# A change to a kernel

A Trainium2 kernel in raw Bass. Each change is traced through the code before it is run; then its result is given, and at the end why.

## The inputs

From the reference program:

~~~python
kernel_name = 'mk_vit_tower_postln_d1_tok_img256_r4_887709'
~~~

The reference program's inputs, by name, type and shape:

~~~text
x: float32 [4, 64, 128, 64]
L0_tok_W: float32 [64, 1152]
L0_attn_Wq: float32 [64, 64]
L0_attn_bq: float32 [64]
L0_attn_Wk: float32 [64, 64]
L0_attn_bk: float32 [64]
L0_attn_Wv: float32 [64, 64]
L0_attn_bv: float32 [64]
L0_ffn_Wq_pk: float32 [64, 512]
L0_ffn_pk_keys: float32 [2, 64, 8, 32]
L0_ffn_Wq: float32 [64, 512]
L0_ffn_keys_table: float32 [32768, 64]
L0_ffn_values_table: float32 [32768, 64]
L0_ffn_Wo: float32 [512, 64]
~~~

## The kernel

This version passes the check below.

~~~python
from contextlib import ExitStack
import concourse.bass as bass
from concourse import mybir
F32, F16, U32 = mybir.dt.float32, mybir.dt.float16, mybir.dt.uint32
ALU = mybir.AluOpType
ACT = mybir.ActivationFunctionType
AX_X = mybir.AxisListType.X
B, C, T, V = 4, 64, 128, 64
PATCH, STRIDE = 16, 8
N = T // STRIDE
S = V * N
P = 128
TPB = S // P
TILES = B * TPB
VT = P // N
D = 64
FREQS = PATCH // 2 + 1
H, NK, TOPK, DK = 8, 64, 16, 32
NKV = NK * NK
KV = 2 * D
SCALE = D ** -0.5
EPS = 1e-5
NEWTON = 3
NORM_STEPS = 4 + 3 * NEWTON
FRONT_STEPS = 3 + NORM_STEPS
ROUTE_STEPS = 17
NEG = -1e30
LOW = -3e38
SLOTS = 4
GROUP = 4
BLOCKS = [(0, 1, 16), (1, 1, 8), (2, 2, 5), (4, 4, 3), (8, 8, 1)]
CAND = sum(nr * nc_ for _, nr, nc_ in BLOCKS)
PLACES = -(-CAND // 8) * 8
MID = NKV // 2
def build(nc, x, w_tok, w_qkv, w_pk, keys, w_q, table, w_o, dft, ident_d, mask_d, iota_d, hbase_d, out):
    with ExitStack() as ctx:
        def sb(name, shape, dt=F32):
            return ctx.enter_context(nc.sbuf_tensor(name, shape, dt))
        def ps(name, shape):
            return ctx.enter_context(nc.psum_tensor(name, shape, F32))
        def sem(name):
            return ctx.enter_context(nc.semaphore(name))
        ident = sb("ident", [P, P])
        mask = sb("mask", [P, S - P + S])
        iota = sb("iota", [P, PLACES, TOPK], F16)
        hbase = sb("hbase", [P, H, TOPK])
        dftm = sb("dftm", [4 * FREQS, STRIDE])
        weff = sb("weff", [P, STRIDE, D])
        wqkv = sb("wqkv", [D + 1, 3, D])
        wpk = sb("wpk", [DK, 2 * H, D])
        keysT = sb("keysT", [DK, 2 * H, NK])
        msim = sb("msim", [D, 2 * H * NK])
        wffq = sb("wffq", [D, H * D])
        wo = sb("wo", [P, 4, D])
        k1T = sb("k1T", [D, S])
        v1 = sb("v1", [P, TPB, D])
        kT = sb("kT", [D, H, S])
        vs = sb("vs", [P, TPB, H, D])
        xin = sb("xin", [P, T * VT])
        hT = sb("hT", [D + 1, P])
        hn = sb("hn", [P, D])
        q1T = sb("q1T", [D, P])
        mask1 = sb("mask1", [P, S])
        mask2 = sb("mask2", [P, S])
        sm = sb("sm", [P, S])
        prob = sb("prob", [P, S])
        pT = sb("pT", [P, S])
        col = sb("col", [P, 16])
        y1 = sb("y1", [P, D])
        x1 = sb("x1", [P, D])
        x1c = sb("x1c", [P, D])
        x1T = sb("x1T", [D, P])
        sims = sb("sims", [P, 2, H, NK])
        rest = sb("rest", [P, 2, GROUP, NK])
        rs = sb("rs", [P, 2, GROUP, TOPK])
        ri = sb("ri", [P, 2, GROUP, TOPK], U32)
        code1 = sb("code1", [P, GROUP, TOPK])
        cs = sb("cs", [P, GROUP, CAND])
        cs2 = sb("cs2", [P, GROUP, CAND])
        cc = sb("cc", [P, GROUP, CAND])
        fs = sb("fs", [P, GROUP, TOPK])
        fd = sb("fd", [P, GROUP, TOPK])
        fe = sb("fe", [P, GROUP, TOPK])
        pos = sb("pos", [P, GROUP, TOPK], U32)
        posh = sb("posh", [P, GROUP, TOPK], F16)
        eq = sb("eq", [P, GROUP, PLACES, TOPK], F16)
        ccm = sb("ccm", [P, GROUP, PLACES, TOPK], F16)
        picked = sb("picked", [P, GROUP, TOPK])
        fsum = sb("fsum", [P, 2, GROUP])
        idx = sb("idx", [P, H, TOPK], U32)
        wgt = sb("wgt", [P, H, TOPK])
        G = sb("G", [P, SLOTS, TOPK, KV])
        wtok = G[0:4 * FREQS].rearrange("p s k (h c) -> p (s k) (h c)", c=C)
        kvn = sb("kvn", [P, KV])
        qT = sb("qT", [D, H, P])
        on = sb("on", [P, H * D])
        oT = sb("oT", [P, 4, P])
        col2 = [sb(f"col2_{i}", [P, 4]) for i in range(2)]
        colb = sb("colb", [P, 16])
        y2 = sb("y2", [P, D])
        yo = sb("yo", [P, D])
        psS = ps("psS", [P, S])
        psT = ps("psT", [P, S])
        psA = ps("psA", [P, 512])
        psK = ps("psK", [P, 512])
        psO = ps("psO", [P, 512])
        psF = ps("psF", [D, P])
        c_loaded = sem("c_loaded")
        zeroed = sem("zeroed")
        wtok_zeroed = sem("wtok_zeroed")
        prep_pe = sem("prep_pe")
        prep_act = sem("prep_act")
        x_loaded = sem("x_loaded")
        tok_done = sem("tok_done")
        hT_ready = sem("hT_ready")
        proj_done = sem("proj_done")
        qkv_ready = sem("qkv_ready")
        mask1_ready = sem("mask1_ready")
        mask2_ready = sem("mask2_ready")
        s1_done = sem("s1_done")
        s1_masked = sem("s1_masked")
        p1_ready = sem("p1_ready")
        p1T_done = sem("p1T_done")
        p1T_ready = sem("p1T_ready")
        pv1_done = sem("pv1_done")
        x1_ready = sem("x1_ready")
        x1T_done = sem("x1T_done")
        x1T_ready = sem("x1T_ready")
        sims_done = sem("sims_done")
        sims_ready = sem("sims_ready")
        fd_ready = sem("fd_ready")
        fe_ready = sem("fe_ready")
        routed = sem("routed")
        gathered = [sem(f"gathered{i}") for i in range(SLOTS)]
        weighted = sem("weighted")
        combined = sem("combined")
        kv_summed = sem("kv_summed")
        v_ready = sem("v_ready")
        kT_done = sem("kT_done")
        kT_ready = sem("kT_ready")
        qT_done = sem("qT_done")
        qT_ready = sem("qT_ready")
        s2_done = sem("s2_done")
        s2_masked = sem("s2_masked")
        p2_ready = sem("p2_ready")
        p2T_done = sem("p2T_done")
        p2T_ready = sem("p2T_ready")
        pv2_done = sem("pv2_done")
        o_ready = sem("o_ready")
        oT_done = sem("oT_done")
        oT_ready = sem("oT_ready")
        wo_done = sem("wo_done")
        y_ready = sem("y_ready")
        stored = sem("stored")
        yo_free = sem("yo_free")
        cc_ready = sem("cc_ready")
        ccm_ready = sem("ccm_ready")
        front_step = sem("front_step")
        route_step = sem("route_step")
        mix_step = sem("mix_step")
        scores_step = sem("scores_step")
        own_waits = sem("own_waits")
        back_step = sem("back_step")
        consts = [
            (ident[:], ident_d), (mask[:], mask_d), (iota[:].rearrange("p c k -> p (c k)"), iota_d),
            (hbase[:].rearrange("p h k -> p (h k)"), hbase_d), (dftm[:], dft),
            (wqkv[:], w_qkv), (wpk[:], w_pk), (keysT[:], keys), (wffq[:], w_q),
            (wo[:], w_o.rearrange("(c p) o -> p c o", p=P)),
        ]
        w_rows = w_tok.rearrange("o (r c) -> r o c", c=C)
        n_rows = 2 * FREQS
        block = ctx.enter_context(nc.Block())
        def tile_in_batch(t):
            return t % TPB
        def own(engine):
            engine.sem_inc(own_waits, 1)
        @block.sync
        def _(sp):
            def load_x(t):
                src = x[bass.ds(t, 1)].rearrange("o c s v -> (o c) s v")
                view = xin[:].rearrange("p (s v) -> p s v", v=VT)
                sp.dma_start(view[0:C], src).then_inc(x_loaded, 16)
                sp.dma_start(view[C:P, 0:T - STRIDE], src[:, STRIDE:T]).then_inc(x_loaded, 16)
                sp.dma_start(view[C:P, T - STRIDE:T],
                             src[:, T - 1:T].broadcast_to([C, STRIDE, VT])).then_inc(x_loaded, 16)
            load_x(0)
            sp.sem_inc(yo_free, 1)
            sp.wait_ge(wtok_zeroed, 1)
            sp.dma_start(wtok[0:n_rows, :, 0:C], w_rows).then_inc(c_loaded, 16)
            sp.dma_start(wtok[n_rows:2 * n_rows, :, C:P], w_rows).then_inc(c_loaded, 16)
            for dst, src in consts:
                sp.dma_start(dst, src).then_inc(c_loaded, 16)
            sp.wait_ge(tok_done, 1)
            load_x(1)
            def store(t):
                sp.wait_ge(y_ready, t + 1)
                own(sp)
                sp.dma_start(out[bass.ds(t, 1)].rearrange("o p d -> (o p) d"), yo[:]).then_inc(stored, 16)
                sp.wait_ge(stored, 16 * t + 16)
                sp.sem_inc(yo_free, 1)
            with sp.Fori(0, TILES - 2) as t:
                sp.wait_ge(tok_done, t + 2)
                own(sp)
                load_x(t + 2)
                store(t)
            store(TILES - 2)
            store(TILES - 1)
        @block.gpsimd
        def _(pool):
            nc.gpsimd.memset(vs[:], 0.0)
            nc.gpsimd.memset(kT[:], 0.0).then_inc(zeroed, 1)
            def gathers(t, first):
                for h in range(H):
                    if h % GROUP == 0:
                        pool.wait_ge(routed, 2 * t + h // GROUP + 1)
                    if not (first and h < SLOTS):
                        pool.wait_ge(combined, H * t + h - SLOTS + 1)
                    own(pool)
                    for k in range(TOPK):
                        pool.indirect_dma_start(
                            G[:, h % SLOTS, k, :], None, table,
                            bass.IndirectOffsetOnAxis(idx[:, h, k:k + 1], 0),
                        ).then_inc(gathered[h % SLOTS], 16)
            gathers(0, True)
            with pool.Fori(1, TILES) as t:
                gathers(t, False)
        @block.tensor
        def _(pe):
            def scores_T(done):
                for j in range(TPB):
                    last = pe.transpose(psT[:, j * P:(j + 1) * P], prob[:, j * P:(j + 1) * P], ident[:])
                last.then_inc(done, 1)
            pe.wait_ge(c_loaded, 16 * (2 + len(consts)))
            for o in range(D):
                pe.matmul(psS[:, o * STRIDE:(o + 1) * STRIDE], wtok[:, o, :], dftm[:], start=True, stop=True)
            for i in range(2 * H):
                last = pe.matmul(psT[0:D, i * NK:(i + 1) * NK], wpk[:, i, :], keysT[:, i, :], start=True, stop=True)
            last.then_inc(prep_pe, 1)
            pe.wait_ge(prep_act, 1)
            def front_tokens(t):
                pe.wait_ge(x_loaded, 48 * t + 48)
                xv = xin[:].rearrange("p (n s v) -> p s v n", s=STRIDE, v=VT)
                for s in range(STRIDE):
                    last = pe.matmul(psA[0:D, 0:P], weff[:, s, :], xv[:, s], start=(s == 0), stop=(s == STRIDE - 1))
                last.then_inc(tok_done, 1)
                pe.wait_ge(hT_ready, t + 1)
                pe.matmul(psA[0:D, 128:256], wqkv[:, 0, :], hT[:], start=True, stop=True)
                pe.matmul(psA[0:D, 256:384], wqkv[:, 1, :], hT[:], start=True, stop=True)
                pe.matmul(psA[:, 384:448], hT[:], wqkv[:, 2, :], start=True, stop=True)
                pe.transpose(psA[:, 448:512], hT[0:D, :], ident[0:D, 0:D]).then_inc(proj_done, 1)
            def front_attention(t):
                pe.wait_ge(qkv_ready, t + 1)
                for j in range(2):
                    last = pe.matmul(psS[:, j * 512:(j + 1) * 512], q1T[:], k1T[:, j * 512:(j + 1) * 512],
                                     start=True, stop=True)
                last.then_inc(s1_done, 1)
                pe.wait_ge(p1_ready, t + 1)
                scores_T(p1T_done)
                pe.wait_ge(p1T_ready, t + 1)
                for j in range(TPB):
                    last = pe.matmul(psA[:, 0:D], pT[:, j * P:(j + 1) * P], v1[:, j, :],
                                     start=(j == 0), stop=(j == TPB - 1))
                last.then_inc(pv1_done, 1)
            def front_scores(t):
                pe.wait_ge(x1_ready, t + 1)
                own(pe)
                pe.transpose(psA[0:D, 128:256], x1[:], ident[:]).then_inc(x1T_done, 1)
                pe.wait_ge(x1T_ready, t + 1)
                for j in range(2):
                    last = pe.matmul(psS[:, j * 512:(j + 1) * 512], x1T[:], msim[:, j * 512:(j + 1) * 512],
                                     start=True, stop=True)
                last.then_inc(sims_done, 1)
                pe.wait_ge(sims_ready, t + 1)
            def queries(t):
                for h in range(H):
                    last = pe.matmul(psT[0:D, h * P:(h + 1) * P], wffq[:, h * D:(h + 1) * D], x1T[:],
                                     start=True, stop=True)
                last.then_inc(qT_done, 1)
                pe.wait_ge(qT_ready, t + 1)
            def slot(new, old, first_tile=False):
                if old:
                    t, h = old
                    pe.wait_ge(kT_ready, H * t + h + 1)
                    for j in range(2):
                        last = pe.matmul(psS[:, j * 512:(j + 1) * 512], qT[:, h, :], kT[:, h, j * 512:(j + 1) * 512],
                                         start=True, stop=True)
                    last.then_inc(s2_done, 1)
                if new:
                    t, h = new
                    pe.wait_ge(weighted, H * t + h + 1)
                    rows = G[:, h % SLOTS].rearrange("p k d -> p (k d)")
                    for k in range(4):
                        last = pe.matmul(psK[:], ident[:], rows[:, k * 512:(k + 1) * 512], start=(k == 0), stop=(k == 3))
                    last.then_inc(combined, 1)
                if old:
                    t, h = old
                    pe.wait_ge(p2_ready, H * t + h + 1)
                    scores_T(p2T_done)
                if new:
                    t, h = new
                    pe.wait_ge(kv_summed, H * t + h + 1)
                    own(pe)
                    pe.transpose(psF[:], kvn[:, 0:D], ident[:]).then_inc(kT_done, 1)
                if old:
                    t, h = old
                    pe.wait_ge(p2T_ready, H * t + h + 1)
                    pe.wait_ge(v_ready, H * t + h + 1)
                    if not (first_tile and h == 0):
                        pe.wait_ge(o_ready, H * t + h)
                    for j in range(TPB):
                        last = pe.matmul(psO[:, h % 2 * D:(h % 2 + 1) * D], pT[:, j * P:(j + 1) * P], vs[:, j, h, :],
                                         start=(j == 0), stop=(j == TPB - 1))
                    last.then_inc(pv2_done, 1)
            def back(t):
                pe.wait_ge(o_ready, H * t + H)
                for c in range(4):
                    last = pe.transpose(psT[:, c * P:(c + 1) * P], on[:, c * P:(c + 1) * P], ident[:])
                last.then_inc(oT_done, 1)
                pe.wait_ge(oT_ready, t + 1)
                for c in range(4):
                    last = pe.matmul(psO[:, 2 * D:3 * D], oT[:, c, :], wo[:, c, :], start=(c == 0), stop=(c == 3))
                last.then_inc(wo_done, 1)
            def tile(t, first_tile=False, last_tile=False):
                for h in range(H):
                    slot((t, h), (t, h - 1) if h else None if first_tile else (t - 1, H - 1), first_tile)
                    if h == 0:
                        queries(t)
                    if h == 1 and not first_tile:
                        back(t - 1)
                    if not last_tile:
                        if h == 1:
                            front_tokens(t + 1)
                        if h == 2:
                            front_attention(t + 1)
                        if h == 3:
                            front_scores(t + 1)
            front_tokens(0)
            front_attention(0)
            front_scores(0)
            tile(0, first_tile=True)
            with pe.Fori(1, TILES - 1) as t:
                tile(t)
            tile(TILES - 1, last_tile=True)
            slot(None, (TILES - 1, H - 1))
            back(TILES - 1)
        @block.scalar
        def _(act):
            act.wait_ge(prep_pe, 1)
            nc.scalar.copy(weff[:].rearrange("p s o -> p o s"), psS[:, 0:512].rearrange("p (o s) -> p o s", s=STRIDE))
            nc.scalar.copy(msim[:], psT[0:D, :])
            act.wait_ge(zeroed, 4)
            nc.scalar.copy(hn[:], ident[:, 0:D]).then_inc(prep_act, 1)
            def mask_for(t, dst, ready):
                at = (TPB - 1) * P - tile_in_batch(t) * P
                nc.scalar.copy(dst[:], mask[:, bass.ds(at, S)]).then_inc(ready, 1)
            def front_tokens(t):
                j = tile_in_batch(t)
                mask_for(t, mask1, mask1_ready)
                act.wait_ge(tok_done, t + 1)
                nc.scalar.copy(hT[0:D, :], psA[0:D, 0:P]).then_inc(hT_ready, 1)
                act.wait_ge(proj_done, t + 1)
                nc.scalar.mul(q1T[:], psA[0:D, 128:256], SCALE)
                nc.scalar.copy(k1T[:, bass.ds(j * P, P)], psA[0:D, 256:384])
                nc.scalar.copy(v1[:, bass.ds(j, 1), :].rearrange("p o d -> p (o d)"), psA[:, 384:448])
                nc.scalar.copy(hn[:], psA[:, 448:512]).then_inc(qkv_ready, 1)
            def front_attention(t):
                act.wait_ge(s1_masked, t + 1)
                nc.scalar.activation(prob[:], sm[:], ACT.Exp, bias=col[:, 1:2], accum_out=col[:, 2:3]).then_inc(p1_ready, 1)
                act.wait_ge(p1T_done, t + 1)
                nc.scalar.copy(pT[:], psT[:]).then_inc(p1T_ready, 1)
            def front_scores(t):
                act.wait_ge(x1T_done, t + 1)
                nc.scalar.copy(x1T[:], psA[0:D, 128:256]).then_inc(x1T_ready, 1)
                act.wait_ge(sims_done, t + 1)
                nc.scalar.copy(sims[:].rearrange("p a h k -> p (a h k)"), psS[:]).then_inc(sims_ready, 1)
            def route(t, r):
                act.wait_ge(cc_ready, 2 * t + r + 1)
                nc.scalar.copy(ccm[:, :, 0:CAND, :], cc[:, :, :, None].broadcast_to([P, GROUP, CAND, TOPK])).then_inc(ccm_ready, 1)
                act.wait_ge(fd_ready, 2 * t + r + 1)
                nc.scalar.activation(fe[:], fd[:], ACT.Exp).then_inc(fe_ready, 1)
            def queries(t):
                mask_for(t, mask2, mask2_ready)
                act.wait_ge(qT_done, t + 1)
                nc.scalar.mul(qT[:].rearrange("p h q -> p (h q)"), psT[0:D, :], SCALE).then_inc(qT_ready, 1)
            def slot(new, old):
                if old:
                    t, h = old
                    c = col2[h % 2]
                    act.wait_ge(s2_masked, H * t + h + 1)
                    nc.scalar.activation(prob[:], sm[:], ACT.Exp, bias=c[:, 1:2], accum_out=c[:, 2:3]).then_inc(p2_ready, 1)
                if new:
                    t, h = new
                    act.wait_ge(kv_summed, H * t + h + 1)
                    nc.scalar.copy(vs[:, bass.ds(tile_in_batch(t), 1), h, :].rearrange("p o d -> p (o d)"),
                                   kvn[:, D:KV]).then_inc(v_ready, 1)
                if old:
                    t, h = old
                    act.wait_ge(p2T_done, H * t + h + 1)
                    nc.scalar.copy(pT[:], psT[:]).then_inc(p2T_ready, 1)
                if new:
                    t, h = new
                    act.wait_ge(kT_done, H * t + h + 1)
                    nc.scalar.copy(kT[:, h, bass.ds(tile_in_batch(t) * P, P)], psF[:]).then_inc(kT_ready, 1)
            def back(t):
                act.wait_ge(oT_done, t + 1)
                nc.scalar.copy(oT[:].rearrange("p c q -> p (c q)"), psT[:, 0:512]).then_inc(oT_ready, 1)
            def tile(t, first_tile=False, last_tile=False):
                for h in range(H):
                    slot((t, h), (t, h - 1) if h else None if first_tile else (t - 1, H - 1))
                    if h == 0:
                        queries(t)
                    if h == 1 and not first_tile:
                        back(t - 1)
                    if not last_tile:
                        if h == 1:
                            front_tokens(t + 1)
                        if h == 2:
                            front_attention(t + 1)
                        if h == 3:
                            front_scores(t + 1)
                        if h == 4 or h == 6:
                            route(t + 1, (h - 4) // 2)
            front_tokens(0)
            front_attention(0)
            front_scores(0)
            route(0, 0)
            route(0, 1)
            tile(0, first_tile=True)
            with act.Fori(1, TILES - 1) as t:
                tile(t)
            tile(TILES - 1, last_tile=True)
            slot(None, (TILES - 1, H - 1))
            back(TILES - 1)
        @block.vector
        def _(dve):
            def steps(s, per_call, call, first=0, last=None):
                k = [first]
                def link(ins):
                    k[0] += 1
                    assert k[0] <= per_call
                    ins.then_inc(s, 1)
                    dve.wait_ge(s, per_call * call + k[0])
                    return ins
                def closed():
                    assert k[0] == (per_call if last is None else last), k
                return link, closed
            nc.vector.memset(wtok, 0.0).then_inc(wtok_zeroed, 1)
            nc.vector.memset(k1T[:], 0.0).then_inc(zeroed, 1)
            nc.vector.memset(v1[:], 0.0).then_inc(zeroed, 1)
            nc.vector.memset(hT[D:D + 1, :], 1.0)
            nc.vector.memset(ccm[:], 0.0).then_inc(zeroed, 1)
            def norm(link, y, c, dst):
                link(nc.vector.bn_stats(c[:, 4:10], y[:]))
                own(dve)
                link(nc.vector.bn_aggr(c[:, 10:12], c[:, 4:10]))
                v, y0, t = c[:, 13:14], c[:, 12:13], c[:, 14:15]
                link(nc.vector.tensor_scalar(v, c[:, 11:12], EPS, None, ALU.add))
                link(nc.vector.tensor_scalar(y0.bitcast(U32), v.bitcast(U32), -0.5, float(0x5F3759DF), ALU.mult, ALU.add))
                for _ in range(NEWTON):
                    link(nc.vector.scalar_tensor_tensor(out=t, in0=v, scalar=y0, in1=y0, op0=ALU.mult, op1=ALU.mult))
                    link(nc.vector.tensor_scalar(t, t, -0.5, 1.5, ALU.mult, ALU.add))
                    link(nc.vector.tensor_scalar(y0, y0, t, None, ALU.mult))
                return nc.vector.tensor_scalar(dst[:], y[:], c[:, 10:11], c[:, 12:13], ALU.subtract, ALU.mult)
            def masked_max(link, m, c):
                own(dve)
                link(nc.vector.tensor_tensor_reduce(out=sm[:], in0=psS[:], in1=m[:], scale=1.0, scalar=LOW,
                                                    op0=ALU.add, op1=ALU.max, accum_out=c[:, 0:1]))
                return nc.vector.tensor_scalar(c[:, 1:2], c[:, 0:1], -1.0, None, ALU.mult)
            def front_attention(t):
                link, closed = steps(front_step, FRONT_STEPS, t, 0, 1)
                dve.wait_ge(s1_done, t + 1)
                dve.wait_ge(mask1_ready, t + 1)
                masked_max(link, mask1, col).then_inc(s1_masked, 1)
                closed()
            def front_scores(t):
                link, closed = steps(front_step, FRONT_STEPS, t, 1)
                dve.wait_ge(p1_ready, t + 1)
                link(nc.vector.reciprocal(col[:, 3:4], col[:, 2:3]))
                dve.wait_ge(pv1_done, t + 1)
                link(nc.vector.scalar_tensor_tensor(out=y1[:], in0=psA[:, 0:D], scalar=col[:, 3:4], in1=hn[:],
                                                    op0=ALU.mult, op1=ALU.add))
                norm(link, y1, col, x1).then_inc(x1_ready, 1)
                closed()
            rows = [(a, g) for a in range(2) for g in range(GROUP)]
            def route_keys(t, r):
                link, closed = steps(route_step, ROUTE_STEPS, 2 * t + r, 0, 6)
                if r == 0:
                    dve.wait_ge(sims_ready, t + 1)
                    own(dve)
                for a, g in rows:
                    last = nc.vector.max(rs[:, a, g, 0:8], sims[:, a, GROUP * r + g, :])
                link(last)
                own(dve)
                for a, g in rows:
                    nc.vector.max_index(ri[:, a, g, 0:8], rs[:, a, g, 0:8], sims[:, a, GROUP * r + g, :])
                for a, g in rows:
                    last = nc.vector.match_replace(rest[:, a, g, :], rs[:, a, g, 0:8], sims[:, a, GROUP * r + g, :], LOW)
                link(last)
                own(dve)
                for a, g in rows:
                    last = nc.vector.max(rs[:, a, g, 8:16], rest[:, a, g, :])
                link(last)
                own(dve)
                for a, g in rows:
                    last = nc.vector.max_index(ri[:, a, g, 8:16], rs[:, a, g, 8:16], rest[:, a, g, :])
                link(last)
                link(nc.vector.tensor_scalar(code1[:], ri[:, 1], float(NK), float(-MID), ALU.mult, ALU.add))
                def pairs(dst, row, column):
                    at = 0
                    for r0, nr, n_c in BLOCKS:
                        shape = [P, GROUP, nr, n_c]
                        ins = nc.vector.tensor_tensor(
                            dst[:, :, at:at + nr * n_c].rearrange("p g (r c) -> p g r c", c=n_c),
                            row[:, :, r0:r0 + nr, None].broadcast_to(shape),
                            column[:, :, None, 0:n_c].broadcast_to(shape), ALU.add)
                        at += nr * n_c
                    return ins
                pairs(cc, ri[:, 0], code1[:]).then_inc(cc_ready, 1)
                link(pairs(cs, rs[:, 0], rs[:, 1]))
                closed()
            def route_pairs(t, r):
                link, closed = steps(route_step, ROUTE_STEPS, 2 * t + r, 6, 11)
                own(dve)
                for g in range(GROUP):
                    last = nc.vector.max(fs[:, g, 0:8], cs[:, g, :])
                link(last)
                own(dve)
                for g in range(GROUP):
                    nc.vector.max_index(pos[:, g, 0:8], fs[:, g, 0:8], cs[:, g, :])
                for g in range(GROUP):
                    last = nc.vector.match_replace(cs2[:, g, :], fs[:, g, 0:8], cs[:, g, :], LOW)
                link(last)
                own(dve)
                for g in range(GROUP):
                    last = nc.vector.max(fs[:, g, 8:16], cs2[:, g, :])
                link(last)
                nc.vector.tensor_tensor(fd[:], fs[:], fs[:, :, 0:1].broadcast_to([P, GROUP, TOPK]),
                                        ALU.subtract).then_inc(fd_ready, 1)
                for g in range(GROUP):
                    last = nc.vector.max_index(pos[:, g, 8:16], fs[:, g, 8:16], cs2[:, g, :])
                link(last)
                link(nc.vector.tensor_copy(posh[:], pos[:]))
                closed()
            def route_rows(t, r):
                link, closed = steps(route_step, ROUTE_STEPS, 2 * t + r, 11)
                heads = slice(GROUP * r, GROUP * (r + 1))
                shape = [P, GROUP, PLACES, TOPK]
                link(nc.vector.tensor_tensor(eq[:], posh[:, :, None, :].broadcast_to(shape),
                                             iota[:, None, :, :].broadcast_to(shape), ALU.is_equal))
                dve.wait_ge(ccm_ready, 2 * t + r + 1)
                link(nc.vector.tensor_tensor(eq[:], eq[:], ccm[:], ALU.mult))
                dve.wait_ge(fe_ready, 2 * t + r + 1)
                nc.vector.tensor_reduce(fsum[:, 0, :], fe[:], AX_X, ALU.add)
                n = PLACES
                for _ in range(3):
                    n //= 2
                    link(nc.vector.tensor_tensor(eq[:, :, 0:n, :], eq[:, :, 0:n, :], eq[:, :, n:2 * n, :], ALU.add))
                nc.vector.reciprocal(fsum[:, 1, :], fsum[:, 0, :])
                link(nc.vector.tensor_reduce(picked[:], eq[:, :, 0:n, :].rearrange("p g c k -> p g k c"), AX_X, ALU.add))
                nc.vector.tensor_tensor(wgt[:, heads, :], fe[:], fsum[:, 1, :, None].broadcast_to([P, GROUP, TOPK]), ALU.mult)
                nc.vector.tensor_tensor(idx[:, heads, :], picked[:], hbase[:, heads, :], ALU.add).then_inc(routed, 1)
                closed()
            def slot(new, old, older):
                if new:
                    t, h = new
                    dve.wait_ge(routed, 2 * t + h // GROUP + 1)
                    dve.wait_ge(gathered[h % SLOTS], 16 * TOPK * (2 * t + h // SLOTS + 1))
                    g = G[:, h % SLOTS]
                    nc.vector.tensor_tensor(g, g, wgt[:, h, :, None].broadcast_to([P, TOPK, KV]), ALU.mult).then_inc(weighted, 1)
                if older:
                    t, h = older
                    c = col2[h % 2]
                    link, closed = steps(mix_step, 1, H * t + h)
                    dve.wait_ge(p2_ready, H * t + h + 1)
                    link(nc.vector.reciprocal(c[:, 3:4], c[:, 2:3]))
                    dve.wait_ge(pv2_done, H * t + h + 1)
                    nc.vector.tensor_scalar(on[:, h * D:(h + 1) * D], psO[:, h % 2 * D:(h % 2 + 1) * D], c[:, 3:4], None,
                                            ALU.mult).then_inc(o_ready, 1)
                    closed()
                if old:
                    t, h = old
                    link, closed = steps(scores_step, 1, H * t + h)
                    dve.wait_ge(s2_done, H * t + h + 1)
                    dve.wait_ge(mask2_ready, t + 1)
                    masked_max(link, mask2, col2[h % 2]).then_inc(s2_masked, 1)
                    closed()
                if new:
                    t, h = new
                    dve.wait_ge(combined, H * t + h + 1)
                    nc.vector.tensor_reduce(kvn[:], psK[:].rearrange("p (k d) -> p d k", d=KV), AX_X, ALU.add)\
                        .then_inc(kv_summed, 1)
            def back(t):
                link, closed = steps(back_step, 1 + NORM_STEPS, t)
                dve.wait_ge(wo_done, t + 1)
                link(nc.vector.tensor_tensor(y2[:], psO[:, 2 * D:3 * D], x1c[:], ALU.add))
                dve.wait_ge(yo_free, t + 1)
                norm(link, y2, colb, yo).then_inc(y_ready, 1)
                closed()
            def tile(t, first_tile=False, last_tile=False):
                for h in range(H):
                    slot((t, h), (t, h - 1) if h else None if first_tile else (t - 1, H - 1),
                         (t, h - 2) if h > 1 else None if first_tile else (t - 1, H - 2 + h))
                    if h == 1 and not first_tile:
                        back(t - 1)
                    if h == 1:
                        dve.wait_ge(x1_ready, t + 1)
                        nc.vector.tensor_copy(x1c[:], x1[:])
                    if not last_tile:
                        if h == 2:
                            front_attention(t + 1)
                        if h == 3:
                            front_scores(t + 1)
                        if h == 4 or h == 6:
                            route_keys(t + 1, (h - 4) // 2)
                            route_pairs(t + 1, (h - 4) // 2)
                        if h == 5 or h == 7:
                            route_rows(t + 1, (h - 5) // 2)
            dve.wait_ge(c_loaded, 16 * (2 + len(consts)))
            front_attention(0)
            front_scores(0)
            for r in range(2):
                route_keys(0, r)
                route_pairs(0, r)
                route_rows(0, r)
            tile(0, first_tile=True)
            with dve.Fori(1, TILES - 1) as t:
                tile(t)
            tile(TILES - 1, last_tile=True)
            slot(None, (TILES - 1, H - 1), (TILES - 1, H - 2))
            slot(None, None, (TILES - 1, H - 1))
            back(TILES - 1)
def shape_constants():
    import numpy as np
    f = np.arange(FREQS)[:, None]
    rows = []
    for half in range(2):
        angle = 2 * np.pi * f * (np.arange(STRIDE)[None, :] + STRIDE * half) / PATCH
        rows += [np.cos(angle) / np.sqrt(PATCH), -np.sin(angle) / np.sqrt(PATCH)]
    dft = np.concatenate(rows, 0).astype(np.float32)
    ident = np.eye(P, dtype=np.float32)
    strip = np.where(np.arange(2 * S - P)[None, :] <= S - P + np.arange(P)[:, None], 0.0, NEG).astype(np.float32)
    iota = np.broadcast_to(np.arange(PLACES)[None, :, None], (P, PLACES, TOPK)).reshape(P, -1).astype(np.float16)
    hbase = np.broadcast_to((MID + NKV * np.arange(H))[None, :, None], (P, H, TOPK)).reshape(P, -1).astype(np.float32)
    return dft, ident, strip, iota, hbase
def kernel(x, L0_tok_W, L0_attn_Wq, L0_attn_bq, L0_attn_Wk, L0_attn_bk, L0_attn_Wv, L0_attn_bv,
           L0_ffn_Wq_pk, L0_ffn_pk_keys, L0_ffn_Wq, L0_ffn_keys_table, L0_ffn_values_table, L0_ffn_Wo):
    import numpy as np
    import concourse.bacc as bacc
    from concourse.bass_utils import run_bass_kernel_spmd
    dft, ident, strip, iota, hbase = shape_constants()
    a = np.ascontiguousarray
    qkv = np.stack([np.concatenate([np.asarray(w), np.asarray(b)[None, :]], 0) for w, b in
                    ((L0_attn_Wq, L0_attn_bq), (L0_attn_Wk, L0_attn_bk), (L0_attn_Wv, L0_attn_bv))], 1)
    arrays = {
        "x": a(np.asarray(x).reshape(B, C, T, TPB, VT).transpose(0, 3, 1, 2, 4).reshape(TILES, C, T, VT)),
        "w_tok": a(L0_tok_W),
        "w_qkv": a(qkv),
        "w_pk": a(np.asarray(L0_ffn_Wq_pk).reshape(D, 2 * H, DK).transpose(2, 1, 0)),
        "keys": a(np.asarray(L0_ffn_pk_keys).transpose(3, 0, 2, 1).reshape(DK, 2 * H, NK)),
        "w_q": a(L0_ffn_Wq),
        "table": a(np.concatenate([np.asarray(L0_ffn_keys_table), np.asarray(L0_ffn_values_table)], 1)),
        "w_o": a(L0_ffn_Wo),
        "dft": dft, "ident_d": ident, "mask_d": strip, "iota_d": iota, "hbase_d": hbase,
    }
    nc = bacc.Bacc("TRN2", target_bir_lowering=False, num_devices=1)
    aps = {n: nc.dram_tensor(n, v.shape, mybir.dt.from_np(v.dtype), kind="ExternalInput").ap()
           for n, v in arrays.items()}
    out = nc.dram_tensor("out", (TILES, P, D), F32, kind="ExternalOutput").ap()
    build(nc, out=out, **aps)
    r = run_bass_kernel_spmd(nc, [arrays], core_ids=[0])
    return r.results[0]["out"].reshape(B, S, D)
~~~

## The check

Each version is built for the chip and then run in the instruction-level simulator with its race detector on. The run must end, and the outputs must be finite and agree with the reference within bounds. A version can fail by a data race, a semaphore race, a deadlock, NaN or inf, wrong values, a read of memory that it has not written, or a refusal by the build. The simulator fills memory that was never written with NaN and refuses most reads of bytes that still belong to an earlier tile. The race detector takes semaphore waits and drains, with what follows from them, as order. Queue order serves between TensorE's matmuls and transposes, except in the row-tile case below; on another engine it does not order a compute instruction's write after an earlier compute instruction's read, whatever the distance. It also counts as data races, when nothing orders them, two engines on one PSUM bank and 32-partition quadrant, reads included; two matmuls from different row tiles of one tiling mode into one bank and quadrant; and two Pool instructions in which different Q7 cores both read or both write the same 16 partitions, the cores being counted from each operand's start partition. A wait on an engine's compute instruction covers its earlier compute instructions. Most reads of SBUF or PSUM bytes last written under another tensor's name are refused, padding included.

## Change 1, to the kernel above

~~~diff
--- before.py
+++ after.py
@@ -28,6 +28,7 @@
 LOW = -3e38
 SLOTS = 4
 GROUP = 4
+LANES = 4
 BLOCKS = [(0, 1, 16), (1, 1, 8), (2, 2, 5), (4, 4, 3), (8, 8, 1)]
 CAND = sum(nr * nc_ for _, nr, nc_ in BLOCKS)
 PLACES = -(-CAND // 8) * 8
@@ -91,7 +92,8 @@
         wgt = sb("wgt", [P, H, TOPK])
         G = sb("G", [P, SLOTS, TOPK, KV])
         wtok = G[0:4 * FREQS].rearrange("p s k (h c) -> p (s k) (h c)", c=C)
-        kvn = sb("kvn", [P, KV])
+        part = sb("part", [P, LANES, KV])
+        kvn = [sb(f"kvn_{i}", [P, KV]) for i in range(2)]
         qT = sb("qT", [D, H, P])
         on = sb("on", [P, H * D])
         oT = sb("oT", [P, 4, P])
@@ -102,7 +104,6 @@
         psS = ps("psS", [P, S])
         psT = ps("psT", [P, S])
         psA = ps("psA", [P, 512])
-        psK = ps("psK", [P, 512])
         psO = ps("psO", [P, 512])
         psF = ps("psF", [D, P])
         c_loaded = sem("c_loaded")
@@ -132,8 +133,8 @@
         fe_ready = sem("fe_ready")
         routed = sem("routed")
         gathered = [sem(f"gathered{i}") for i in range(SLOTS)]
-        weighted = sem("weighted")
-        combined = sem("combined")
+        rows_used = sem("rows_used")
+        sum_step = sem("sum_step")
         kv_summed = sem("kv_summed")
         v_ready = sem("v_ready")
         kT_done = sem("kT_done")
@@ -214,7 +215,7 @@
                     if h % GROUP == 0:
                         pool.wait_ge(routed, 2 * t + h // GROUP + 1)
                     if not (first and h < SLOTS):
-                        pool.wait_ge(combined, H * t + h - SLOTS + 1)
+                        pool.wait_ge(rows_used, H * t + h - SLOTS + 1)
                     own(pool)
                     for k in range(TOPK):
                         pool.indirect_dma_start(
@@ -285,13 +286,6 @@
                         last = pe.matmul(psS[:, j * 512:(j + 1) * 512], qT[:, h, :], kT[:, h, j * 512:(j + 1) * 512],
                                          start=True, stop=True)
                     last.then_inc(s2_done, 1)
-                if new:
-                    t, h = new
-                    pe.wait_ge(weighted, H * t + h + 1)
-                    rows = G[:, h % SLOTS].rearrange("p k d -> p (k d)")
-                    for k in range(4):
-                        last = pe.matmul(psK[:], ident[:], rows[:, k * 512:(k + 1) * 512], start=(k == 0), stop=(k == 3))
-                    last.then_inc(combined, 1)
                 if old:
                     t, h = old
                     pe.wait_ge(p2_ready, H * t + h + 1)
@@ -300,7 +294,7 @@
                     t, h = new
                     pe.wait_ge(kv_summed, H * t + h + 1)
                     own(pe)
-                    pe.transpose(psF[:], kvn[:, 0:D], ident[:]).then_inc(kT_done, 1)
+                    pe.transpose(psF[:], kvn[h % 2][:, 0:D], ident[:]).then_inc(kT_done, 1)
                 if old:
                     t, h = old
                     pe.wait_ge(p2T_ready, H * t + h + 1)
@@ -373,9 +367,10 @@
                 nc.scalar.copy(x1T[:], psA[0:D, 128:256]).then_inc(x1T_ready, 1)
                 act.wait_ge(sims_done, t + 1)
                 nc.scalar.copy(sims[:].rearrange("p a h k -> p (a h k)"), psS[:]).then_inc(sims_ready, 1)
-            def route(t, r):
+            def route_keys(t, r):
                 act.wait_ge(cc_ready, 2 * t + r + 1)
                 nc.scalar.copy(ccm[:, :, 0:CAND, :], cc[:, :, :, None].broadcast_to([P, GROUP, CAND, TOPK])).then_inc(ccm_ready, 1)
+            def route_pairs(t, r):
                 act.wait_ge(fd_ready, 2 * t + r + 1)
                 nc.scalar.activation(fe[:], fd[:], ACT.Exp).then_inc(fe_ready, 1)
             def queries(t):
@@ -392,7 +387,7 @@
                     t, h = new
                     act.wait_ge(kv_summed, H * t + h + 1)
                     nc.scalar.copy(vs[:, bass.ds(tile_in_batch(t), 1), h, :].rearrange("p o d -> p (o d)"),
-                                   kvn[:, D:KV]).then_inc(v_ready, 1)
+                                   kvn[h % 2][:, D:KV]).then_inc(v_ready, 1)
                 if old:
                     t, h = old
                     act.wait_ge(p2T_done, H * t + h + 1)
@@ -409,6 +404,7 @@
                     slot((t, h), (t, h - 1) if h else None if first_tile else (t - 1, H - 1))
                     if h == 0:
                         queries(t)
+                        route_pairs(t, 1)
                     if h == 1 and not first_tile:
                         back(t - 1)
                     if not last_tile:
@@ -418,13 +414,16 @@
                             front_attention(t + 1)
                         if h == 3:
                             front_scores(t + 1)
-                        if h == 4 or h == 6:
-                            route(t + 1, (h - 4) // 2)
+                        if h == 4 or h == 7:
+                            route_keys(t + 1, 0 if h == 4 else 1)
+                        if h == 5:
+                            route_pairs(t + 1, 0)
             front_tokens(0)
             front_attention(0)
             front_scores(0)
-            route(0, 0)
-            route(0, 1)
+            route_keys(0, 0)
+            route_pairs(0, 0)
+            route_keys(0, 1)
             tile(0, first_tile=True)
             with act.Fori(1, TILES - 1) as t:
                 tile(t)
@@ -560,13 +559,28 @@
                 nc.vector.tensor_tensor(wgt[:, heads, :], fe[:], fsum[:, 1, :, None].broadcast_to([P, GROUP, TOPK]), ALU.mult)
                 nc.vector.tensor_tensor(idx[:, heads, :], picked[:], hbase[:, heads, :], ALU.add).then_inc(routed, 1)
                 closed()
-            def slot(new, old, older):
+            def slot(new, old, older, meanwhile=None, first_tile=False):
                 if new:
                     t, h = new
                     dve.wait_ge(routed, 2 * t + h // GROUP + 1)
                     dve.wait_ge(gathered[h % SLOTS], 16 * TOPK * (2 * t + h // SLOTS + 1))
-                    g = G[:, h % SLOTS]
-                    nc.vector.tensor_tensor(g, g, wgt[:, h, :, None].broadcast_to([P, TOPK, KV]), ALU.mult).then_inc(weighted, 1)
+                    link, closed = steps(sum_step, TOPK // LANES + 1, H * t + h)
+                    for k in range(TOPK):
+                        row, w, to = G[:, h % SLOTS, k, :], wgt[:, h, k:k + 1], part[:, k % LANES, :]
+                        if k < LANES:
+                            last = nc.vector.tensor_scalar(to, row, w, None, ALU.mult)
+                        else:
+                            last = nc.vector.scalar_tensor_tensor(out=to, in0=row, scalar=w, in1=to,
+                                                                  op0=ALU.mult, op1=ALU.add)
+                        if k % LANES == LANES - 1:
+                            link(last)
+                    dve.sem_inc(rows_used, 1)
+                    link(nc.vector.tensor_tensor(part[:, 0:2, :], part[:, 0:2, :], part[:, 2:4, :], ALU.add))
+                    if not (first_tile and h < 2):
+                        dve.wait_ge(v_ready, H * t + h - 1)
+                        dve.wait_ge(kT_done, H * t + h - 1)
+                    nc.vector.tensor_tensor(kvn[h % 2][:], part[:, 0, :], part[:, 1, :], ALU.add).then_inc(kv_summed, 1)
+                    closed()
                 if older:
                     t, h = older
                     c = col2[h % 2]
@@ -584,11 +598,8 @@
                     dve.wait_ge(mask2_ready, t + 1)
                     masked_max(link, mask2, col2[h % 2]).then_inc(s2_masked, 1)
                     closed()
-                if new:
-                    t, h = new
-                    dve.wait_ge(combined, H * t + h + 1)
-                    nc.vector.tensor_reduce(kvn[:], psK[:].rearrange("p (k d) -> p d k", d=KV), AX_X, ALU.add)\
-                        .then_inc(kv_summed, 1)
+                if meanwhile:
+                    meanwhile()
             def back(t):
                 link, closed = steps(back_step, 1 + NORM_STEPS, t)
                 dve.wait_ge(wo_done, t + 1)
@@ -598,8 +609,13 @@
                 closed()
             def tile(t, first_tile=False, last_tile=False):
                 for h in range(H):
+                    meanwhile = {0: lambda: route_pairs(t, 1), 1: lambda: route_rows(t, 1)}
+                    if not last_tile:
+                        meanwhile[5] = lambda: route_pairs(t + 1, 0)
+                        meanwhile[6] = lambda: route_rows(t + 1, 0)
+                        meanwhile[7] = lambda: route_keys(t + 1, 1)
                     slot((t, h), (t, h - 1) if h else None if first_tile else (t - 1, H - 1),
-                         (t, h - 2) if h > 1 else None if first_tile else (t - 1, H - 2 + h))
+                         (t, h - 2) if h > 1 else None if first_tile else (t - 1, H - 2 + h), meanwhile.get(h), first_tile)
                     if h == 1 and not first_tile:
                         back(t - 1)
                     if h == 1:
@@ -610,18 +626,15 @@
                             front_attention(t + 1)
                         if h == 3:
                             front_scores(t + 1)
-                        if h == 4 or h == 6:
-                            route_keys(t + 1, (h - 4) // 2)
-                            route_pairs(t + 1, (h - 4) // 2)
-                        if h == 5 or h == 7:
-                            route_rows(t + 1, (h - 5) // 2)
+                        if h == 4:
+                            route_keys(t + 1, 0)
             dve.wait_ge(c_loaded, 16 * (2 + len(consts)))
             front_attention(0)
             front_scores(0)
-            for r in range(2):
-                route_keys(0, r)
-                route_pairs(0, r)
-                route_rows(0, r)
+            route_keys(0, 0)
+            route_pairs(0, 0)
+            route_rows(0, 0)
+            route_keys(0, 1)
             tile(0, first_tile=True)
             with dve.Fori(1, TILES - 1) as t:
                 tile(t)
~~~

### Trace

1. The diff, hunk by hunk.
 - `LANES = 4` is added.
 - `part` [P,4,128] is added and `kvn` becomes two tensors.
 - `psK` goes.
 - `weighted` and `combined` give way to `rows_used` and `sum_step`.
 - Pool's reuse wait on `G` moves to `rows_used`.
 - PE loses the four psK matmuls and reads `kvn[h % 2]`.
 - ACT's `route` is split: `route_keys` at h = 4 and 7, `route_pairs` at h = 5 and at h = 0 of the next tile. Its `vs` copy reads `kvn[h % 2]`.
 - DVE's `slot` does the weighted sum in `part` and takes a `meanwhile`.
 - DVE's `tile` spreads routing: pairs(t,1) at h=0, rows(t,1) at h=1, keys(t+1,0) at 4, pairs at 5, rows at 6, keys(t+1,1) at 7. The prologue matches.

2. Space. Growth is 2048 + 512 = 2560 B per partition. The tensors in order give 180096 B before, with `kT` and `G` at 32768 each, the five [P,S] tiles at 20480, `vs` 16384, and `eq` and `ccm` 14336 (CAND 54, PLACES 56). Now it is 182656 B, well under about 208 KiB. PSUM falls from 8 banks to 7.

3. `sum_step` count. `steps(sum_step, TOPK // LANES + 1, H * t + h)` allows 5. Links fire at k = 3, 7, 11, 15, then on the fold: 5, so `closed()` holds. Call 0 waits 1..5, call 1 waits 6..10, and call 255 ends at 1280. Only DVE increments it and each increment is waited, so no other increment can meet the wait.

4. Data inside one sum. k=0..3 write lanes 0..3; k=4 reads lane 0 under `in1=to`. Is that ordered? The link at k=3 waits on a DVE instruction that covers the three before it. The same holds at 7, 11 and 15. The fold of lanes 2,3 into 0,1 follows the wait at 15, and the `kvn` add follows the fold's wait. Every lane is written by a multiply before it is read. The scalar `wgt[:, h, k:k+1]` is [P,1], a legal pointer scalar, and all operands are fp32 SBUF starting at partition 0.

5. Does the next slot's write to `part` race with the unlinked `kvn` add that reads lanes 0 and 1? DVE queue order would not serve. At tile 0 h=0, `old` and `older` are None, but `meanwhile` runs `route_pairs(0, 1)`, whose links wait on later DVE instructions and so cover the add. At h=1, `old`=(0,0) links in `masked_max`. In every later slot `older` links its reciprocal. The lanes are free by the next multiply.

6. `rows_used`. `dve.sem_inc(rows_used, 1)` is a sequencer increment, and the Trainium skill's PSUM page warns that such increments do not signal completion of work merely dispatched. Here it stands after the sequencer has passed the wait of `link(last)` at k=15, a completion increment covering all 16 reads of `G`. Pool at (t,4) waits `H*t + 1`, which is head 0 done. At (1,0) it waits 5, which is (0,4) done. Slot numbers agree, and `gathered` cannot be filled early because the next gather waits here.

7. `kvn` reuse. Head (t,h) waits `v_ready` and `kT_done` at `H*t+h-1`. At (0,2) that is 1, head 0 copied and transposed; at (1,0) it is 7, head (0,6). H is even, so parity carries over tiles. The skipped waits are at heads 0 and 1 of tile 0, first writes. ACT and PE read after `kv_summed`, each with the same parity.

8. What went with the psK block: PE's wait on `weighted` and DVE's on `combined`. Do other buffers lean on them?
 - `psS` is rewritten after `p2_ready`, behind `s2_masked`.
 - `psO` is written after `o_ready` at `H*t+h`; its `wo` columns are read by DVE's `back` before the `o_ready` that frees the bank.
 - `psF` is rewritten after `kT_ready` of the head before, waited at the start of the PE slot.
 - `sm` is rewritten after `older` waits `p2_ready`.
 - `on[:, 0:D]` of the new tile is written after `wo_done`.

 None needs the missing waits.

9. `route_step` order. Per index 2t+r the ranges 0–6, 6–11, 11–17 run as before: keys(t+1,0) at 4, pairs 5, rows 6, keys(t+1,1) at 7, pairs next h=0, rows h=1. The prologue ends with keys(0,1), exactly what tile 0 continues. The last tile still runs its h=0 and h=1 entries. The lambdas read `t`, fixed during the call.

10. Routing buffers held longer. `sims` is read by keys(t+1,1) at h=7 and overwritten by ACT at h=3 of the next tile, behind `x1_ready` through PE; that is after the reads. `cc` is rewritten after rows of the previous half waited `ccm_ready`. `ccm` is overwritten after a `cc_ready` later than the linked multiply. `fe` is overwritten after an `fd_ready` later than the reads. `cs` survives from h=7 to h=0 with no writer between.

11. `wgt` and `idx`. Rows(t+1,0) at h=6 writes heads 0–3, whose sums are linked and whose gathers were waited by slots 0–3. Rows(t,1) at h=1 writes heads 4–7, last used in tile t-1 and likewise waited. Slot 4 waits `routed` 2t+2 before reading its new weights.

12. Deadlock. DVE h=1 waits `fe_ready` 2t+2; ACT supplies it after `queries(t)`, which needs PE's slot (t,0), which needs DVE's slot 0, already issued with `fd_ready`. For the scores, DVE slot 1 needs PE slot 1, which needs `qT_ready` and `kT_ready`, both before ACT's `route_pairs`. ACT h=7 waits `cc_ready` 2t+4 from DVE's slot 7, whose needs are ACT and PE work of slots 6 and 7 before that point. Pool at h=4 waits `routed` 2t+2 from DVE h=1, ahead of slot 4's gather wait. DVE slot h's `kvn` write needs `kT_done` of h-2 only. No cycle appears.

13. Values. Lane sums add the same 16 weighted rows in another association, all fp32.

14. Weighing: nothing fails in the steps above. The riskiest access is the next slot's multiply into `part` after the unlinked `kvn` add. `link(nc.vector.reciprocal(c[:, 3:4], c[:, 2:3]))`, or `meanwhile()` in the first slot, or `masked_max` at h=1 of tile 0, closes it. The forecast is a pass.

Verdict before the run: it passes the check (chance of passing: 90 in 100).

### Result

The version passed the check.

## Why change 1 passed

A near version failed with a data race:

~~~text
RaceCondition: Single-core race (core 0)
WRITE(kvn) without proper synchronization with prior op READ(kvn) which is Activation instruction #17, but this WRITE is only synchronized with Activation instructions through #15.
Prior Instruction I-1918 : ACT TensorCopy wait:S[kv_summed]>=1 out=[dt.float32@vs_set:[[4096, 128], [1, 64]]] in=[dt.float32@kvn_set+64:[[128, 128], [1, 64]]]  update:S[v_ready]++1
Current Instruction I-2646 : DVE TensorTensor wait:S[sum_step]>=10 out=[dt.float32@kvn_set:[[128, 128], [1, 128]]] in=[dt.float32@part_set:[[512, 128], [1, 128]], dt.float32@part_set+128:[[512, 128], [1, 128]]] op=AluOpType.add  update:S[kv_summed]++1
~~~

From that version to this one (the hunks that bear on the fault; 2 others are left out):

~~~diff
--- before.py
+++ after.py
@@ -94,5 +94,5 @@
         wtok = G[0:4 * FREQS].rearrange("p s k (h c) -> p (s k) (h c)", c=C)
         part = sb("part", [P, LANES, KV])
-        kvn = sb("kvn", [P, KV])
+        kvn = [sb(f"kvn_{i}", [P, KV]) for i in range(2)]
         qT = sb("qT", [D, H, P])
         on = sb("on", [P, H * D])
@@ -295,5 +295,5 @@
                     pe.wait_ge(kv_summed, H * t + h + 1)
                     own(pe)
-                    pe.transpose(psF[:], kvn[:, 0:D], ident[:]).then_inc(kT_done, 1)
+                    pe.transpose(psF[:], kvn[h % 2][:, 0:D], ident[:]).then_inc(kT_done, 1)
                 if old:
                     t, h = old
@@ -388,5 +388,5 @@
                     act.wait_ge(kv_summed, H * t + h + 1)
                     nc.scalar.copy(vs[:, bass.ds(tile_in_batch(t), 1), h, :].rearrange("p o d -> p (o d)"),
-                                   kvn[:, D:KV]).then_inc(v_ready, 1)
+                                   kvn[h % 2][:, D:KV]).then_inc(v_ready, 1)
                 if old:
                     t, h = old
@@ -577,5 +577,8 @@
                     dve.sem_inc(rows_used, 1)
                     link(nc.vector.tensor_tensor(part[:, 0:2, :], part[:, 0:2, :], part[:, 2:4, :], ALU.add))
-                    nc.vector.tensor_tensor(kvn[:], part[:, 0, :], part[:, 1, :], ALU.add).then_inc(kv_summed, 1)
+                    if not (first_tile and h < 2):
+                        dve.wait_ge(v_ready, H * t + h - 1)
+                        dve.wait_ge(kT_done, H * t + h - 1)
+                    nc.vector.tensor_tensor(kvn[h % 2][:], part[:, 0, :], part[:, 1, :], ALU.add).then_inc(kv_summed, 1)
                     closed()
                 if older:
~~~

The easiest place to break is DVE's write of `kvn`, which moved from the end of `slot` to its start. In the kernel before the change it came after `dve.wait_ge(s2_done, H * t + h + 1)` for the old head. PE raises that only after `kT_ready` of the same head, and ACT raises `kT_ready` after its `vs` copy, so both readers had finished.

The near version kept one `kvn` and wrote it early. Its message names ACT's `vs` copy of head 0 (`kv_summed>=1`) as the read, and the DVE add behind `sum_step>=10`, the second call's fifth link, as the write. ACT was ordered only through #15, while the read is #17. PE's transpose read had no wait either; the message does not name it.

Now `kvn[h % 2]` sends head 1 to another tensor. Head 2 returns to the first after `dve.wait_ge(v_ready, H * t + h - 1)` and the same on `kT_done`, both 1: head 0 copied and transposed. By the code, the previous slot's `s2_done` wait already implies both, so the second buffer is the decisive part; two buffers without the waits is not run. The deciding rule is the check's: the race detector takes semaphore waits, with what follows from them, as order, and a wait on an engine's compute instruction covers its earlier compute instructions.

On a chip. No chip run of this version is shown, and a pass in the simulator leaves that open.

The trace in hindsight. The forecast was right. Step 7 decided it: 1 at (0,2) and 7 at (1,0) recount, and parity carries because `H` is 8. Step 14 ranked the `part` reuse as riskiest, while the near run broke on `kvn`, which step 7 had closed. Recounted: 180096 B and 182656 B, 7 PSUM banks, 5 links per call, 1280 after 256 calls, `rows_used` 5 at (1,0). The pass settles the doubts in steps 5, 6 and 12 for the simulator. No step rested on left-out lines.

To carry over. When a shared buffer's write is moved earlier in a pipelined loop, find which waits formerly stood before it and check that each reader on another engine is still ordered before the next write of that buffer.
